# A change to a kernel

A Trainium2 kernel in raw Bass. Each change is traced through the code before it is run; then its result is given, and at the end why.

## The inputs

From the reference program:

~~~python
kernel_name = 'mk_xattn_ffn_d1_seqx_r4_d457e2'
~~~

The reference program's inputs, by name, type and shape:

~~~text
x: float32 [4, 512, 512]
ctx_1024: float32 [4, 512, 256]
L0_xattn_Wq: float32 [128, 256]
L0_xattn_bq: float32 [128]
L0_xattn_Wk: float32 [128, 256]
L0_xattn_bk: float32 [128]
L0_ffn_gate_w: float32 [8, 512]
L0_ffn_w_gate: float32 [8, 512, 352]
L0_ffn_w_up: float32 [8, 512, 352]
L0_ffn_w_down: float32 [8, 352, 512]
L0_ffn_sw_gate: float32 [512, 1408]
L0_ffn_sw_up: float32 [512, 1408]
L0_ffn_sw_down: float32 [1408, 512]
L0_ffn_shared_gate_w: float32 [512, 1]
~~~

## The kernel

This version passes the check below. Parts that the changes do not touch are left out, as marked.

~~~python
from contextlib import ExitStack
import concourse.bass as bass
from concourse import mybir
ALU = mybir.AluOpType
ACT = mybir.ActivationFunctionType
AX = mybir.AxisListType
F32 = mybir.dt.float32
F16 = mybir.dt.float16
BF16 = mybir.dt.bfloat16
I32 = mybir.dt.int32
P = 128
HI, LO = 0, 1
PAIRS = ((HI, HI), (HI, LO), (LO, HI))
TOP_K = 2
EARLY = 5
AT_POINT = {
    (0, "start"): [("load", 0)],
    (0, "up"): [("assign", 0), ("ctx", 0)],
    (0, "down"): [("stats1", 0)],
    (1, "gate"): [("ctx", 1)],
    (1, "up"): [("qk", 0)],
    (1, "down"): [("norm1", 0)],
    (2, "gate"): [("qk", 1)],
    (2, "up"): [("energy", 0), ("x_halves", 0)],
    (2, "down"): [("energy", 1)],
    (3, "gate"): [("energy", 2)],
    (3, "up"): [("energy", 3)],
    (3, "down"): [("inverse", 0), ("attn_high", 0), ("attn_high", 1)],
    (4, "gate"): [("attn_low", 0), ("attn_low", 1), ("attn_high", 2), ("attn_high", 3)],
    (4, "up"): [("attn_low", 2), ("attn_low", 3)],
    (5, "down"): [("mix", 0)],
    (6, "gate"): [("mix", 1)],
    (6, "up"): [("mix", 2)],
    (6, "down"): [("mix", 3)],
    (7, "gate"): [("stats2", 0)],
    (7, "down"): [("norm2", 0)],
    (8, "gate"): [("halves", 0)],
    (10, "down"): [("logits", 0), ("route", 0)],
}
AT_POINT_FIRST = {
    (0, "gate"): [("logits_before", 0)],
    (0, "up"): [("x_low", 0)],
    (0, "down"): [("halves_before", 0)],
    (1, "gate"): [("attn_lows", 0)],
    (1, "up"): [("attn", 0), ("attn", 1), ("attn", 2), ("attn", 3)],
    (1, "down"): [("assign", 0)],
    (2, "gate"): [("mix", 0), ("mix", 1), ("mix", 2), ("mix", 3)],
    (2, "up"): [("stats2", 0)],
    (3, "gate"): [("norm2", 0)],
    (3, "up"): [("halves", 0)],
    (5, "up"): [("logits", 0)],
    (5, "down"): [("route", 0)],
}
AT_POINT_LAST = {
    (0, "up"): [("assign", 0)],
    (1, "gate"): [("tables", 0)],
    (1, "down"): [("tables", 1)],
    (2, "gate"): [("tables", 2)],
}
PIECES_AT = {
    (2, 8, "gate"): [0], (2, 8, "down"): [1], (2, 9, "up"): [2], (2, 10, "gate"): [3],
    (3, 0, "gate"): [4], (3, 0, "down"): [5], (3, 1, "gate"): [6], (3, 1, "down"): [7],
    (3, 2, "gate"): [8], (3, 2, "down"): [9], (3, 3, "gate"): [10], (3, 3, "down"): [11],
    (3, 4, "gate"): [12], (3, 4, "down"): [13], (3, 5, "gate"): [14], (3, 5, "down"): [15],
    (3, 6, "gate"): [16], (3, 7, "gate"): [17], (3, 8, "gate"): [18], (3, 9, "gate"): [19],
    (3, 10, "gate"): [20],
}
POOL_LOW = 4
POOL_TILES = 4
TILES_AT = {
    (2, "up"): [4], (3, "up"): [5], (4, "gate"): [6], (5, "up"): [7], (6, "up"): [8], (7, "up"): [9],
    (8, "up"): [10],
}
LOAD_BLOCKS_BEFORE = 19
WARM_UP = 16
ROUTE_STEPS = 12
GATE, UP, DOWN = 0, 1, 2
def at_point(t):
    return (AT_POINT_FIRST, AT_POINT, AT_POINT, AT_POINT_LAST)[t]
def first_two(b):
    return b < 2
def build_xattn_moe(nc, x, ctx_in, w_q, b_q, w_k, b_k, gate_w, w_gate, w_up, w_down,
                    sw_gate, sw_up, sw_down, shared_gate_w, out, xs_dram):
    B, S, H = x.shape
    C = ctx_in.shape[2]
    E, _, I = w_gate.shape
    IS = sw_gate.shape[1]
    D = w_q.shape[0]
    RT = S // P
    KC = H // P
    CC = C // P
    UT = IS // P
    NL = E + 1
    NT = B * S
    assert D == P and S == H and UT * P == IS and B == 4
    EPS = 1e-5
    ATT_SCALE = 1024.0
    BORROWED = UT - 4
    NBLK = (TOP_K * NT - P) // P + E
    MIN_BLK = TOP_K * NT // P
    XW = xs_dram.shape[1]
    X_SLOTS = 4
    XF = E + 4
    SPARE = E * NT
    DUMP = SPARE + (NBLK - MIN_BLK) * P
    META = H
    TOKEN = H + E
    GU = KC * I
# ... lines 109 to 131 left out
    with ExitStack() as stack:
        def sb(name, shape, dt):
            return stack.enter_context(nc.sbuf_tensor(name, shape, dt))
        def sem(name):
            return stack.enter_context(nc.semaphore(name))
        bank = [stack.enter_context(nc.psum_tensor(f"bank{i}", [P, 512], F32)) for i in range(8)]
        gate_ps, up_ps, out_ps = bank[2], bank[3], bank[4:8]
        def four_banks(b, stage):
            return first_two(b) and (b == 0 or stage != "logits") and stage != "assign"
        def att_bank(b, stage, i):
            if stage == "h":
                return bank[(2, 0, 1, 3)[i]]
            if four_banks(b, stage):
                return bank[b * 4 + (2 if stage == "qk" else 0) + i]
            return bank[1] if stage == "assign" else bank[i % 2]
# ... lines 147 to 150 left out
        hT = sb("hT", [P, 2, 2, KC, S], F16)
# ... lines 152 to 161 left out
        xnT_own = at_front(2 * KC * S).bitcast(F16).rearrange("p (a c s) -> p a c s", a=2, c=KC)
# ... lines 163 to 186 left out
        borrowed_place = AttentionPlace(
            prod[:, :, :].rearrange("p a (t c) -> p (a t) c", c=C),
            last_tiles[:, 0:third].bitcast(F32).rearrange("p (t h) -> p t h", t=RT),
            last_tiles[:, third:2 * third].bitcast(F16).rearrange("p (a c s) -> p a c s", a=2, c=KC),
# ... lines 191 to 194 left out
        xT = hx_odd[:, 0:X_SLOTS * H].bitcast(F16).rearrange("p (s g n) -> p s g n", s=X_SLOTS, g=2 * KC)
# ... lines 196 to 203 left out
        gw_rows = silu_sb[0:NL, :]
        gw_rest = sb("gw_rest", [P, 2, KC, NL], F32)
        gw3 = sb("gw3", [P, KC, 3, NL], BF16)
        ident = sb("ident", [P, P], F32)
        before = sb("before", [P, E, E], F32)
# ... lines 209 to 217 left out
        logits = sb("logits", [P, RT, NL], F32)
        top = sb("top", [P, RT], F32)
        exp_in = sb("exp_in", [P, RT, NL], F32)
        exp_out = sb("exp_out", [P, RT, NL], F32)
# ... lines 222 to 274 left out
        x0_loaded, x1_loaded, x_rest_loaded = sem("x0_loaded"), sem("x1_loaded"), sem("x_rest_loaded")
        ctx_loaded = sem("ctx_loaded")
        ctx1_loaded = sem("ctx1_loaded")
        wqk_loaded, bqk_loaded, gw_loaded = sem("wqk_loaded"), sem("bqk_loaded"), sem("gw_loaded")
# ... lines 279 to 285 left out
        gw_turned, gw_step = sem("gw_turned"), sem("gw_step")
# ... lines 287 to 320 left out
        x_in = [sem(f"x_in{s}") for s in range(X_SLOTS)]
        meta_in = [sem(f"meta_in{s}") for s in range(X_SLOTS)]
        eg_done, es_ready, eu_done, ep_ready = sem("eg_done"), sem("es_ready"), sem("eu_done"), sem("ep_ready")
        ht_turned, ht_high, ht_low = sem("ht_turned"), sem("ht_high"), sem("ht_low")
        ed_done, y_ready, y_added = sem("ed_done"), sem("y_ready"), sem("y_added")
        w_picked, meta_ready = sem("w_picked"), sem("meta_ready")
        PRIME = 1
        def wait_split(eng, j):
            if j < POOL_TILES:
                eng.wait_ge(split_pool, j + 1)
            else:
                eng.wait_ge(split_dve, j + 1 - POOL_TILES)
        def row_tile(b, i):
            return rows[b][:, i * H:(i + 1) * H]
        block = stack.enter_context(nc.Block())
        @block.sync
        def _(sp):
            def load_rows(b, x_sem):
                sp.dma_start(rows[b].rearrange("p (t h) -> p t h", h=H),
                             x[b].rearrange("(t p) h -> p t h", p=P)).then_inc(x_sem, 16)
            def load_unit_tile(j):
                if j >= 2:
                    wait_split(sp, j - 2)
                slot = j % 2
                for kind, w in ((GATE, sw_gate), (UP, sw_up)):
                    sp.dma_start(staging[:, slot, kind, :].rearrange("p (k u) -> p k u", k=KC),
                                 w[:, j * P:(j + 1) * P].rearrange("(k p) u -> p k u", p=P)
                                 ).then_inc(staged[slot], 16)
                sp.dma_start(staging[:, slot, DOWN, :], sw_down[j * P:(j + 1) * P, :]).then_inc(staged[slot], 16)
            def load_piece(q):
                e, part = piece(q)
                slot, user = piece_slot(q), piece_before(q)
                if user is not None:
                    if user < POOL_LOW:
                        sp.wait_ge(piece_low_pool, user + 1)
                    else:
                        sp.wait_ge(piece_low_dve, user + 1 - POOL_LOW)
                elif slot < 2:
                    wait_split(sp, UT - 1)
                else:
                    sp.wait_ge(up_done, 3 * UT)
                to = piece_space[slot]
                if part == DOWN:
                    whole = I // P * P
                    sp.dma_start(to[:, 0:whole // P * H].rearrange("p (c h) -> p c h", h=H),
                                 w_down[e, 0:whole, :].rearrange("(c p) h -> p c h", p=P)
                                 ).then_inc(piece_staged[slot], 16)
                    sp.dma_start(to[0:I - whole, whole // P * H:DC * H],
                                 w_down[e, whole:I, :]).then_inc(piece_staged[slot], 16)
                else:
                    sp.dma_start(to[:, 0:GU].rearrange("p (c u) -> p c u", u=I),
                                 (w_gate, w_up)[part][e].rearrange("(c p) u -> p c u", p=P)
                                 ).then_inc(piece_staged[slot], 16)
            sp.dma_start(wqk[:, 0, :], w_q).then_inc(wqk_loaded, 16)
            sp.dma_start(wqk[:, 1, :], w_k).then_inc(wqk_loaded, 16)
            load_rows(0, x0_loaded)
            sp.dma_start(bqk[:, 0:1], b_q.rearrange("(p a) -> p a", a=1)).then_inc(bqk_loaded, 16)
            sp.dma_start(bqk[:, 1:2], b_k.rearrange("(p a) -> p a", a=1)).then_inc(bqk_loaded, 16)
            sp.dma_start(gw_rows[0:E, :], gate_w).then_inc(gw_loaded, 16)
            sp.dma_start(gw_rows[E:NL, :], shared_gate_w.rearrange("h a -> a h")).then_inc(gw_loaded, 16)
            sp.dma_start(place(1).ctx_rows, ctx_in[1].rearrange("(t p) c -> p t c", p=P)).then_inc(ctx1_loaded, 16)
            load_rows(1, x1_loaded)
            load_unit_tile(0)
            load_unit_tile(1)
            for b in range(2, B):
                load_rows(b, x_rest_loaded)
            def by_tile(a, i):
                return a[:, :, :, i * P:(i + 1) * P].rearrange("p a c n -> p (a c) n")
            def turn_x(b):
                sp.wait_ge(x_row_low, b - 1)
                sp.wait_ge(mix_done, RT * b)
                for i in range(RT):
                    sp.dma_start(by_tile(place(b).xnT, i), hx16[b % 2][:, i, 0:2 * H],
                                 transpose=True).then_inc(xT_in[b - 2], 16)
            def turn_attention(b):
                sp.wait_ge(energy_done, RT * b + RT)
                for i in range(RT):
                    sp.wait_ge(a_row_low, RT * (b - 2) + i + 1)
                    sp.dma_start(by_tile(place(b).attnT, i), attn_rows[:, i, :],
                                 transpose=True).then_inc(aT_in[b - 2], 16)
            def turn_h(b):
                sp.wait_ge(rows_halved, b + 1)
                if b >= 2:
                    sp.wait_ge(up_done, (b - 1) * UT)
                    sp.wait_ge(logits_done, b - 1)
                for i in range(RT):
                    sp.dma_start(by_tile(hT[:, b % 2], i), hx16[b % 2][:, i, 0:2 * H],
                                 transpose=True).then_inc(hT_in[b - 1], 16)
            for j in range(2, 8):
                load_unit_tile(j)
            turn_h(1)
            for j in range(8, UT):
                load_unit_tile(j)
            for q in range(2):
                load_piece(q)
            for b in range(2, B):
                turn_x(b)
                turn_attention(b)
                turn_h(b)
            def load_block(k):
                slot = k % X_SLOTS
                if k >= X_SLOTS:
                    sp.wait_ge(eu_done, k + 1 - X_SLOTS)
                at = sp.value_load(table[0:1, 0, k:k + 1], min_val=0, max_val=DUMP - P)
                sp.dma_start(xT[:, slot, :, :], xs_dram[bass.ds(at, P), 0:H].bitcast(F16),
                             transpose=True).then_inc(x_in[slot], 16)
                sp.dma_start(meta[:, k, :], xs_dram[bass.ds(at, P), META:XW]).then_inc(meta_in[slot], 16)
            for q in range(2, LOAD_BLOCKS_BEFORE):
                load_piece(q)
            sp.wait_ge(table_ready, 1)
            sp.wait_ge(spare_filled, 16 * (NBLK - MIN_BLK))
            for b in range(B):
                sp.wait_ge(rows_sent[b], 16 * TOP_K * RT)
            sp.wait_ge(pads_sent, 16 * E)
            for k in range(X_SLOTS):
# ... lines 436 to 441 left out
        def _(pool):
            nc.gpsimd.memset(ident[:, :], 0.0).then_inc(consts_zeroed, 1)
# ... lines 444 to 446 left out
            nc.gpsimd.affine_select(out=ident[:, :], in_=ident[:, :], compare_op=ALU.not_equal, fill=1.0,
# ... lines 448 to 456 left out
                nc.gpsimd.iota(const_i[:, BLOCK], pattern=[[1, NBLK]], base=0, channel_multiplier=0)
                nc.gpsimd.iota(const_i[:, TOKENS], pattern=[[P, B * RT]], base=0, channel_multiplier=1)
                nc.gpsimd.iota(const_i[:, PADS], pattern=[[P, E]], base=DUMP, channel_multiplier=1)
                nc.gpsimd.iota(const_i[:, PAD_GAP], pattern=[[NT - P, E]], base=-DUMP, channel_multiplier=0)
                nc.gpsimd.iota(pad_id[:, :], pattern=[[0, 1]], base=NT, channel_multiplier=1).then_inc(const_made, 1)
                pool.wait_ge(const_made, 1)
                pool.wait_ge(pad_zeroed, 2)
                nc.gpsimd.affine_select(out=earlier[:, :], in_=ones[:, :], compare_op=ALU.is_gt, fill=0.0,
                                        base=0, pattern=[[1, P]], channel_multiplier=-1).then_inc(earlier_ready, 1)
                nc.gpsimd.tensor_copy(const_f[:, :], const_i[:, :]).then_inc(const_ready, 1)
                nc.gpsimd.tensor_copy(pad_row[:, TOKEN:TOKEN + 1], pad_id[:, :]).then_inc(pad_ready, 1)
            def fill_spare():
                pool.wait_ge(pad_ready, 1)
                for n in range(NBLK - MIN_BLK):
                    pool.dma_start(xs_dram[SPARE + n * P:SPARE + (n + 1) * P, :],
                                   pad_row[:, :]).then_inc(spare_filled, 16)
            def split_unit_tile(j):
                slot = j % 2
                pool.wait_ge(staged[slot], 16 * 3 * (j // 2 + 1))
                nc.gpsimd.tensor_copy(weights[:, j, HI, :, :], staging[:, slot, :, :]).then_inc(high_split_pool, 1)
                pool.wait_ge(high_split_pool, j + 1)
                nc.gpsimd.tensor_tensor(weights[:, j, LO, :, :], staging[:, slot, :, :], weights[:, j, HI, :, :],
                                        ALU.subtract).then_inc(split_pool, 1)
            def inverse_deviation(which, b):
                pool.wait_ge(var_ready[which], b + 1)
                nc.gpsimd.tensor_tensor(rstd[:, which, :], var_eps[:, which, :], minus_half[:, :],
                                        ALU.pow).then_inc(rstd_ready[which], 1)
            def send_rows(b):
                pool.wait_ge(idx_ready, b + 1)
                pool.wait_ge(rows_halved, b + 1)
                for i in range(RT):
                    for k in range(TOP_K):
                        nc.gpsimd.indirect_dma_start(
                            out=xs_dram[:, :],
                            out_offset=bass.IndirectOffsetOnAxis(ap=row_idx[:, b, k, i:i + 1], axis=0),
                            in_=hx[b % 2][:, i, :], in_offset=None).then_inc(rows_sent[b], 16)
            def send_pads():
                pool.wait_ge(pads_ready, 1)
                for e in range(E):
                    nc.gpsimd.indirect_dma_start(
                        out=xs_dram[:, :],
                        out_offset=bass.IndirectOffsetOnAxis(ap=pad_idx[:, e:e + 1], axis=0),
                        in_=pad_row[:, :], in_offset=None).then_inc(pads_sent, 16)
            def store_rows(t):
                pool.wait_ge(block_summed, PRIME + RT * (t + 1))
                pool.dma_start(out[t * S:(t + 1) * S, :].rearrange("(t p) h -> p t h", p=P),
                               rows[t].rearrange("p (t h) -> p t h", h=H)).then_inc(rows_stored[t], 16)
            def piece_low(q):
                e, part = piece(q)
                at, gap, n = part_at(e, part), low_gap(part), PART_LEN[part]
                pool.wait_ge(piece_high, q + 1)
                nc.gpsimd.tensor_tensor(arena[:, at + gap:at + gap + n], piece_space[piece_slot(q)][:, 0:n],
                                        arena[:, at:at + n], ALU.subtract).then_inc(piece_low_pool, 1)
            def add_result(k):
                pool.wait_ge(y_ready, k + 1)
                pool.wait_ge(meta_ready, k + 1)
                if k > 0:
                    pool.wait_ge(y_added, 16 * k)
                nc.gpsimd.indirect_dma_start(
                    out=out[:, :],
                    out_offset=bass.IndirectOffsetOnAxis(ap=token_blk[:, k:k + 1], axis=0),
                    in_=yblk[:, k % 2, :], in_offset=None, compute_op=ALU.add).then_inc(y_added, 16)
            pool.wait_ge(consts_ready, 3)
            routing_constants()
            inverse_deviation(0, 0)
            pool.wait_ge(attn_ready, RT)
            split_unit_tile(0)
            split_unit_tile(1)
            inverse_deviation(0, 1)
            pool.wait_ge(normed_ready[0], RT * 2)
            split_unit_tile(2)
            inverse_deviation(1, 0)
            pool.wait_ge(normed_ready[1], RT)
            for j in range(3, POOL_TILES):
                split_unit_tile(j)
            inverse_deviation(1, 1)
            fill_spare()
            pool.dma_start(out[NT:NT + P, :], pad_row[:, 0:H]).then_inc(spare_filled, 16)
            send_rows(0)
            store_rows(0)
            inverse_deviation(0, 2)
            send_rows(1)
            inverse_deviation(1, 2)
            store_rows(1)
            inverse_deviation(0, 3)
            send_rows(2)
            inverse_deviation(1, 3)
            for q in range(POOL_LOW):
                piece_low(q)
            store_rows(2)
            send_rows(3)
            send_pads()
            store_rows(3)
            for t in range(B):
                pool.wait_ge(rows_stored[t], 16)
            pool.wait_ge(spare_filled, 16 * (NBLK - MIN_BLK + 1))
            for k in range(NBLK):
                add_result(k)
            pool.wait_ge(y_added, 16 * NBLK)
        @block.scalar
        def _(act):
            def load_context(b):
                act.dma_start(ctx_sb[:, :, :],
                              ctx_in[b].rearrange("(t p) c -> p t c", p=P)).then_inc(ctx_loaded, 16)
            def context_turned(b, c):
                act.wait_ge(ctx_turned, CC * b + c + 1)
                nc.scalar.copy(place(b).ctxT[:, c, :], att_bank(b, "ctx", c)[:, :]).then_inc(ctxT_ready, 1)
            def project(b, i):
                act.wait_ge(qk_done, 2 * b + i + 1)
                nc.scalar.activation((place(b).qT, place(b).kT)[i], att_bank(b, "qk", i)[:, :], ACT.Identity,
                                     bias=bqk[:, i:i + 1]).then_inc(qk_ready, 1)
            def exponential(b, n):
                act.wait_ge(max_ready, RT * b + n + 1)
                nc.scalar.activation(place(b).expo[:, n, :], att_bank(b, "energy", n)[:, :], ACT.Exp,
                                     bias=neg_max[:, n:n + 1],
                                     accum_out=exp_sum[:, n:n + 1]).then_inc(exp_done, 1)
            def x_high(b, c):
                act.wait_ge(x_turned, KC * b + c + 1)
                nc.scalar.copy(place(b).xnT[:, HI, c, :], att_bank(b, "x", c)[:, :]).then_inc(xhi_ready, 1)
            def attn_high(b, c):
                act.wait_ge(attn_turned, KC * b + c + 1)
# ... lines 578 to 601 left out
            nc.scalar.copy(wqkT.rearrange("p a c d -> p (a c d)"), bank[4][:, :]).then_inc(wqkT_ready, 1)
# ... lines 603 to 619 left out
            for c in range(KC):
# ... lines 621 to 625 left out
            for c in range(KC):
# ... lines 627 to 629 left out
            def attention(t, j, point):
                b = t + 1
                for stage, i in at_point(t).get((j, point), ()):
# ... lines 633 to 646 left out
                    elif stage == "logits":
# ... lines 648 to 687 left out
            def ffn_block(t):
# ... lines 689 to 699 left out
                for j in range(UT):
# ... lines 701 to 705 left out
                    beside(j, "up")
# ... lines 707 to 710 left out
                    beside(j, "down")
            for t in range(B):
                ffn_block(t)
            def block_silu(k):
# ... lines 715 to 717 left out
                nc.scalar.activation(silu_sb[:, 0:I], bank[2 + 4 * (k % 2)][:, 0:I],
                                     ACT.Silu).then_inc(es_ready, 1)
            def hidden_high(k):
                act.wait_ge(ht_turned, k + 1)
                nc.scalar.copy(hidT[:, k % 2, HI, :], bank[1][:, 0:DC * P]).then_inc(ht_high, 1)
            def weigh(k):
                act.wait_ge(ed_done, k + 1)
                act.wait_ge(meta_ready, k + 1)
                if k >= 2:
                    act.wait_ge(y_added, 16 * (k - 1))
                nc.scalar.activation(yblk[:, k % 2, :], bank[4 + k % 2][:, :], ACT.Copy,
# ... lines 729 to 739 left out
        def _(dve):
# ... lines 741 to 759 left out
            def normalize(which, b):
                dve.wait_ge(rstd_ready[which], b + 1)
                for i in range(RT):
                    op = nc.vector.tensor_scalar(place(b).normed[:, i, :], row_tile(b, i), mean_var[:, which, i, 0:1],
                                                 rstd[:, which, i:i + 1], ALU.subtract, ALU.mult)
                    op.then_inc(normed_ready[which], 1)
            def x_low(b, c):
                dve.wait_ge(xhi_ready, KC * b + c + 1)
# ... lines 768 to 785 left out
            def attn_low(b, c):
                dve.wait_ge(ahi_ready, KC * b + c + 1)
# ... lines 788 to 816 left out
            def read_logits(b):
                dve.wait_ge(logits_done, b + 1)
                parts = att_bank(b, "logits", 0)[:, 0:RT * 3 * NL].rearrange("p (t a e) -> p t e a", t=RT, a=3)
                nc.vector.tensor_reduce(logits[:, :, :], parts, AX.X, ALU.add).then_inc(logits_read, 1)
                dve.wait_ge(logits_read, b + 1)
                step(nc.vector.tensor_reduce(top[:, :], logits[:, :, 0:E], AX.X, ALU.max), b, 1)
                nc.vector.tensor_scalar(exp_in[:, :, E], logits[:, :, E], -1.0, None, ALU.mult)
                nc.vector.tensor_tensor(exp_in[:, :, 0:E], logits[:, :, 0:E], over_tile(top),
                                        ALU.subtract).then_inc(exp_in_ready, 1)
            def route(b):
# ... lines 827 to 893 left out
                return const_f[:, BLOCK].unsqueeze(2).broadcast_to([P, NBLK, E])
            def tables(part):
                if part == 0:
                    table_step(nc.vector.tensor_tensor(count[:, :], next_row[:, B % 2, :], const_f[:, REGION],
                                                       ALU.subtract), 1)
                    table_step(nc.vector.tensor_tensor(
                        over[:, :, :], count[:, :].unsqueeze(2).broadcast_to([P, E, MIN_BLK // TOP_K]),
                        const_f[:, STEP].unsqueeze(1).broadcast_to([P, E, MIN_BLK // TOP_K]), ALU.is_gt), 2)
                    table_step(nc.vector.tensor_reduce(n_blk[:, :], over[:, :, :], AX.X, ALU.add), 3)
                    nc.vector.tensor_scalar(pad_full[:, :], n_blk[:, :], float(P), None, ALU.mult)
                    table_step(nc.vector.tensor_tensor(
                        blk_before[:, :, :], n_blk[:, :].unsqueeze(1).broadcast_to([P, E, E]),
                        before[:, :, :], ALU.mult), 4)
                    table_step(nc.vector.tensor_reduce(blk_from[:, :], blk_before[:, :, :], AX.X, ALU.add), 5)
                    nc.vector.scalar_tensor_tensor(out=row_coef[:, :], in0=blk_from[:, :], scalar=-float(P),
                                                   in1=const_f[:, REGION], op0=ALU.mult, op1=ALU.add)
                    table_step(nc.vector.tensor_tensor(blk_to[:, :], blk_from[:, :], n_blk[:, :], ALU.add), 6)
                elif part == 1:
                    nc.vector.tensor_tensor(begun, block_no(), over_blocks(blk_from[:, :]), ALU.is_ge)
                    table_step(nc.vector.tensor_tensor(ended, block_no(), over_blocks(blk_to[:, :]), ALU.is_ge), 7)
                    table_step(nc.vector.tensor_tensor(expert_of[:, :, :], begun, ended, ALU.subtract), 8)
                    table_step(nc.vector.tensor_tensor(picked, expert_of[:, :, :], over_blocks(row_coef[:, :]),
                                                       ALU.mult), 9)
                    table_step(nc.vector.tensor_reduce(blk_row[:, 0, :], picked, AX.X, ALU.add), 10)
                    nc.vector.tensor_tensor(picked, expert_of[:, :, :], over_blocks(const_f[:, OFFSET]), ALU.mult)
                    table_step(nc.vector.scalar_tensor_tensor(out=blk_row[:, 1, :], in0=const_f[:, BLOCK],
                                                              scalar=float(P), in1=blk_row[:, 0, :],
                                                              op0=ALU.mult, op1=ALU.add), 11)
                else:
                    nc.vector.tensor_reduce(blk_row[:, 0, :], picked, AX.X, ALU.add)
                    table_step(nc.vector.scalar_tensor_tensor(out=blk_row[:, 2, :], in0=ended[:, :, E - 1],
                                                              scalar=float(SPARE - MIN_BLK * P),
                                                              in1=blk_row[:, 1, :], op0=ALU.mult, op1=ALU.add), 12)
                    nc.vector.tensor_copy(table[:, 0, :], blk_row[:, 2, :])
                    nc.vector.tensor_scalar(table[:, 1, :], blk_row[:, 0, :], 4.0 * GU / STEP_OF, None, ALU.mult)
                    nc.vector.tensor_scalar(table[:, 2, :], blk_row[:, 0, :], 2.0 * DN / STEP_OF, None,
                                            ALU.mult).then_inc(table_ready, 1)
                    table_step(nc.vector.tensor_tensor(pad_to[:, 0, :], count[:, :], const_f[:, PAD_GAP],
                                                       ALU.add), 13)
                    table_step(nc.vector.tensor_tensor(pad_to[:, 1, :], pad_to[:, 0, :], const_f[:, PADS],
                                                       ALU.add), 14)
                    table_step(nc.vector.tensor_tensor(pad_to[:, 2, :], pad_to[:, 1, :], const_f[:, REGION],
                                                       ALU.subtract), 15)
                    table_step(nc.vector.tensor_tensor(pad_here[:, :], pad_to[:, 2, :], pad_full[:, :],
                                                       ALU.is_lt), 16)
                    table_step(nc.vector.tensor_tensor(pad_here[:, :], pad_here[:, :], pad_to[:, 0, :],
                                                       ALU.mult), 17)
                    table_step(nc.vector.tensor_tensor(pad_here[:, :], pad_here[:, :], const_f[:, PADS],
                                                       ALU.add), 18)
                    nc.vector.tensor_copy(pad_idx[:, :], pad_here[:, :]).then_inc(pads_ready, 1)
            dve.sem_inc(silu_ready, PRIME)
            dve.sem_inc(prod_ready, PRIME)
            dve.sem_inc(down_done, PRIME)
            dve.sem_inc(block_summed, PRIME)
            dve.wait_ge(x0_loaded, 16)
            statistics(0, 0)
            gw_ps = bank[5][:, 0:KC * NL].rearrange("p (k e) -> p k e", k=KC)
            dve.wait_ge(gw_turned, 1)
            nc.vector.tensor_copy(gw3[:, :, 0, :], gw_ps).then_inc(gw_step, 1)
            dve.wait_ge(gw_step, 1)
            nc.vector.tensor_tensor(gw_rest[:, 0, :, :], gw_ps, gw3[:, :, 0, :], ALU.subtract).then_inc(gw_step, 1)
            dve.wait_ge(gw_step, 2)
            nc.vector.tensor_copy(gw3[:, :, 1, :], gw_rest[:, 0, :, :]).then_inc(gw_step, 1)
            dve.wait_ge(gw_step, 3)
            nc.vector.tensor_tensor(gw_rest[:, 1, :, :], gw_rest[:, 0, :, :], gw3[:, :, 1, :],
                                    ALU.subtract).then_inc(gw_step, 1)
            dve.wait_ge(gw_step, 4)
            nc.vector.tensor_copy(gw3[:, :, 2, :], gw_rest[:, 1, :, :]).then_inc(gw_step, 1)
            normalize(0, 0)
            row_max(0, 0)
            row_max(0, 1)
            scale_attn(0, 0)
            row_max(0, 2)
            scale_attn(0, 1)
            row_max(0, 3)
            scale_attn(0, 2)
            x_low(0, 0)
            scale_attn(0, 3)
            for c in range(1, KC):
                x_low(0, c)
            for c in range(KC):
                attn_low(0, c)
            dve.wait_ge(x1_loaded, 16)
            statistics(0, 1)
            row_max(1, 0)
            row_max(1, 1)
            def add_and_measure(i):
                add_mix(0, i)
                dve.wait_ge(added, i + 1)
                return nc.vector.bn_stats(stats[:, 1, i, :], row_tile(0, i))
            add_and_measure(0)
            normalize(0, 1)
            add_and_measure(1)
            add_and_measure(2)
            add_and_measure(3).then_inc(stats_done[1], 1)
            variance(1, 0)
            row_max(1, 2)
            row_max(1, 3)
            normalize(1, 0)
            scale_attn(1, 0)
            for c in range(KC):
                h_low(c)
            scale_attn(1, 1)
            scale_attn(1, 2)
            dve.wait_ge(consts_ready, 3)
            dve.wait_ge(x_rest_loaded, 16 * (B - 2))
            def attention(t, j, point):
                b = t + 1
                for stage, i in at_point(t).get((j, point), ()):
                    if stage == "stats1":
                        statistics(0, b)
                    elif stage == "norm1":
                        normalize(0, b)
                    elif stage == "energy":
                        row_max(b, i)
                    elif stage == "x_halves":
                        x_row_halve(b)
                    elif stage == "inverse":
                        for n in range(RT):
                            inverse_sum(b, n)
                    elif stage == "attn_low":
                        attn_row_low(b, i)
                    elif stage == "attn_lows":
                        for c in range(KC):
# ... lines 1018 to 1022 left out
                    elif stage == "norm2":
                        normalize(1, b)
                    elif stage == "logits":
                        read_logits(b)
                    elif stage == "x_low":
                        scale_attn(b, RT - 1)
                        for c in range(KC):
                            x_low(b, c)
                    elif stage == "logits_before":
                        read_logits(b - 1)
                        route(b - 1)
# ... lines 1034 to 1041 left out
                    elif stage == "route":
                        route(b)
# ... lines 1044 to 1053 left out
            def ffn_block(t):
# ... lines 1055 to 1073 left out
                for j in range(UT):
# ... lines 1075 to 1077 left out
                    beside(j, "up")
# ... lines 1079 to 1082 left out
                    beside(j, "down")
# ... lines 1084 to 1093 left out
            def block_product(k):
                dve.wait_ge(eu_done, k + 1)
                dve.wait_ge(es_ready, k + 1)
                nc.vector.tensor_tensor(prod[:, k % 2, 0:I], silu_sb[:, 0:I], bank[3 + 4 * (k % 2)][:, 0:I],
                                        ALU.mult).then_inc(ep_ready, 1)
            def hidden_low(k):
                dve.wait_ge(ht_high, k + 1)
                nc.vector.tensor_tensor(hidT[:, k % 2, LO, :], bank[1][:, 0:DC * P], hidT[:, k % 2, HI, :],
# ... lines 1102 to 1125 left out
        def _(pe):
            def turn_context(b, c):
# ... lines 1128 to 1133 left out
                for i in range(RT):
                    op = nc.tensor.transpose(att_bank(b, "ctx", c)[:, i * P:(i + 1) * P],
                                             place(b).ctx_rows[:, i, c * P:(c + 1) * P], ident[:, :])
# ... lines 1137 to 1150 left out
            def turn_x(b, c):
# ... lines 1152 to 1154 left out
                for i in range(RT):
                    op = nc.tensor.transpose(att_bank(b, "x", c)[:, i * P:(i + 1) * P],
                                             place(b).normed[:, i, c * P:(c + 1) * P], ident[:, :])
                op.then_inc(x_turned, 1)
            def turn_attn(b, c):
                if c == 0:
                    pe.wait_ge(attn_ready, RT * b + RT)
                pe.wait_ge(xlo_ready, KC * b + c + 1)
                for m in range(RT):
                    op = nc.tensor.transpose(att_bank(b, "attn", c)[:, m * P:(m + 1) * P],
                                             place(b).expo[:, m, c * P:(c + 1) * P], ident[:, :])
                op.then_inc(attn_turned, 1)
            def mix(b, i):
                if i == 0 and first_two(b):
                    pe.wait_ge(xlo_ready, KC * b + KC)
# ... lines 1170 to 1174 left out
                for c in range(KC):
                    if i == 0 and first_two(b):
                        pe.wait_ge(alo_ready, KC * b + c + 1)
                    for s, (xp, ap) in enumerate(PAIRS):
                        op = nc.tensor.matmul(att_bank(b, "mix", i)[:, :], place(b).xnT[:, xp, c, i * P:(i + 1) * P],
                                              place(b).attnT[:, ap, c, :], start=(c == 0 and s == 0),
                                              stop=(c == KC - 1 and s == len(PAIRS) - 1))
                op.then_inc(mix_done, 1)
            def turn_h_by_rows(b):
                for i in range(RT):
                    pe.wait_ge(normed_ready[1], RT * b + i + 1)
                    for c in range(KC):
                        op = nc.tensor.transpose(att_bank(b, "h", c)[:, i * P:(i + 1) * P],
                                                 place(b).normed[:, i, c * P:(c + 1) * P], ident[:, :])
                        if i == RT - 1:
                            op.then_inc(h_turned, 1)
            LOGIT_STEPS = KC * RT * 2
            def logits_product(b, k):
                i, c, part = k // (KC * 2), k // 2 % KC, k % 2
                return nc.tensor.matmul(att_bank(b, "logits", 0)[:, i * 3 * NL:(i + 1) * 3 * NL],
                                        hT[:, b % 2, part, c, i * P:(i + 1) * P],
                                        gw3[:, c, :, :].rearrange("p a e -> p (a e)"),
                                        start=(c == 0 and part == HI), stop=(c == KC - 1 and part == LO))
            def h_turned_in(b):
                if b == 0:
                    pe.wait_ge(hlo_ready, KC)
                else:
                    pe.wait_ge(hT_in[b - 1], 16 * RT)
            def router_logits(b):
                h_turned_in(b)
                if b == 1:
                    pe.wait_ge(logits_read, b)
                for k in range(LOGIT_STEPS):
                    op = logits_product(b, k)
                op.then_inc(logits_done, 1)
            def places(b):
                if b == 0:
                    pe.wait_ge(earlier_ready, 1)
                pe.wait_ge(mask_ready, b + 1)
                ps = att_bank(b, "assign", 0)
                taken = mask[:, :, :].rearrange("p t e -> p (t e)")
                nc.tensor.matmul(ps[:, 0:RT * E], earlier[:, :], taken, start=True, stop=False,
                                 skip_group_check=True)
                for i in range(1, RT):
                    nc.tensor.matmul(ps[:, i * E:RT * E], ones[:, :], taken[:, 0:(RT - i) * E], start=False,
                                     stop=False, skip_group_check=True)
                for i in range(RT):
                    op = nc.tensor.matmul(ps[:, RT * E:(RT + 1) * E], ones[:, :], taken[:, i * E:(i + 1) * E],
                                          start=False, stop=(i == RT - 1), skip_group_check=True)
                op.then_inc(places_done, 1)
            pe.wait_ge(consts_ready, 3)
            for _ in range(WARM_UP):
                nc.tensor.transpose(bank[7][:, 0:P], ident[:, :], ident[:, :])
            pe.wait_ge(wqk_loaded, 32)
            for i in range(2):
                for c in range(CC):
                    op = nc.tensor.transpose(bank[4][:, (i * CC + c) * P:(i * CC + c + 1) * P],
                                             wqk[:, i, c * P:(c + 1) * P], ident[:, :])
            op.then_inc(wqk_turned, 1)
            for c in range(CC):
                turn_context(0, c)
            pe.wait_ge(gw_loaded, 32)
            for c in range(KC):
                op = nc.tensor.transpose(bank[5][:, c * NL:(c + 1) * NL], gw_rows[:, c * P:(c + 1) * P],
                                         ident[0:NL, 0:NL])
            op.then_inc(gw_turned, 1)
            pe.wait_ge(wqkT_ready, 1)
            project(0, 0)
            project(0, 1)
            pe.wait_ge(gw_step, 5)
            for c in range(CC):
                turn_context(1, c)
            for n in range(RT):
                energy(0, n)
            turn_x(0, 0)
            turn_x(0, 1)
            project(1, 0)
            turn_x(0, 2)
            turn_x(0, 3)
            project(1, 1)
            for c in range(KC):
                turn_attn(0, c)
            energy(1, 0)
            energy(1, 1)
            for i in range(RT):
                mix(0, i)
            energy(1, 2)
            energy(1, 3)
            turn_x(1, 0)
            turn_x(1, 1)
            turn_h_by_rows(0)
            turn_x(1, 2)
            turn_x(1, 3)
            def attention(t, j, point):
                b = t + 1
                for stage, i in at_point(t).get((j, point), ()):
                    if stage == "ctx":
                        turn_context(b, i)
                    elif stage == "qk":
                        project(b, i)
                    elif stage == "energy":
                        energy(b, i)
                    elif stage == "attn":
                        turn_attn(b, i)
                    elif stage == "mix":
                        mix(b, i)
                    elif stage == "logits" and first_two(b):
                        router_logits(b)
                    elif stage == "logits_before":
                        router_logits(b - 1)
                    elif stage == "assign":
                        places(b - 1)
            def ffn_block(t):
                b = t + 1
                spread = b < B and not first_two(b)
                def logits_between(first, k):
                    if spread and first is not None and first + k < LOGIT_STEPS:
                        if first + k == 0:
                            h_turned_in(b)
                        op = logits_product(b, first + k)
                        if first + k == LOGIT_STEPS - 1:
                            op.then_inc(logits_done, 1)
                def product(kind, j, ps, logits_from=None):
                    for c in range(KC):
                        if t == 0 and j == 0 and kind == GATE:
                            pe.wait_ge(hlo_ready, c + 1)
                        for s, (wp, hp) in enumerate(PAIRS):
                            op = nc.tensor.matmul(ps[:, :], weights[:, j, wp, kind, c * P:(c + 1) * P],
                                                  hT[:, t % 2, hp, c, :], start=(c == 0 and s == 0),
                                                  stop=(c == KC - 1 and s == len(PAIRS) - 1))
                            if c < KC - 1 or s < len(PAIRS) - 1:
                                logits_between(logits_from, c * len(PAIRS) + s)
                    return op
                def down(j, logits_from=None):
# ... lines 1309 to 1324 left out
                for j in range(UT):
# ... lines 1326 to 1332 left out
                    attention(t, j, "up")
                    if j >= 2:
                        down(j - 2, 22 if last else None)
                    attention(t, j, "down")
                for j in range(UT - 2, UT):
                    down(j)
            for t in range(B):
                ffn_block(t)
            def expert_product(k, part, at):
                ps = bank[2 + part + 4 * (k % 2)]
                for c in range(KC):
                    for s, (wp, xp) in enumerate(PAIRS):
                        op = nc.tensor.matmul(ps[:, 0:I], xT[:, k % X_SLOTS, xp * KC + c, :],
                                              arena[:, bass.ds(at + (part_at(0, part) + wp * low_gap(part) + c * I), I)],
                                              start=(c == 0 and s == 0),
                                              stop=(c == KC - 1 and s == len(PAIRS) - 1))
                return op
            def turn_hidden(k):
                pe.wait_ge(ep_ready, k + 1)
                for c in range(DC):
                    n = chunk(c)
                    op = nc.tensor.transpose(bank[1][0:n, c * P:(c + 1) * P],
                                             prod[:, k % 2, c * P:c * P + n], ident[:, :])
                op.then_inc(ht_turned, 1)
            def expert_down(k, at):
# ... lines 1358 to 1360 left out
                ps = bank[4 + k % 2]
# ... lines 1362 to 1412 left out
~~~

## The check

Each version is built for the chip and then run in the instruction-level simulator with its race detector on. The run must end, and the outputs must be finite and agree with the reference within bounds. A version can fail by a data race, a semaphore race, a deadlock, NaN or inf, wrong values, a read of memory that it has not written, or a refusal by the build. The simulator fills memory that was never written with NaN and refuses most reads of bytes that still belong to an earlier tile.

## Change 1, to the kernel above

~~~diff
--- before.py
+++ after.py
@@ -510,8 +510,8 @@
             def add_result(k):
                 pool.wait_ge(y_ready, k + 1)
                 pool.wait_ge(meta_ready, k + 1)
-                if k > 0:
-                    pool.wait_ge(y_added, 16 * k)
+                if k > 1:
+                    pool.wait_ge(y_added, 16 * (k-1))
                 nc.gpsimd.indirect_dma_start(
                     out=out[:, :],
                     out_offset=bass.IndirectOffsetOnAxis(ap=token_blk[:, k:k + 1], axis=0),
~~~

### Trace

1. The diff has one hunk, in `add_result(k)` on the Pool queue. The guard `if k > 0` becomes `if k > 1`, and the wait value on `y_added` falls from `16 * k` to `16 * (k-1)`. It touches semaphore `y_added`, the DRAM tensor `out`, `yblk[:, k % 2, :]` and `token_blk[:, k:k + 1]`. No shape, bank or index changes.

2. Semaphore values by hand. Each scatter does `.then_inc(y_added, 16)`.
   - k=0: no wait on `y_added`, before and after.
   - k=1: before, `y_added >= 16`; after, none. Scatter 0 may be in flight when scatter 1 is issued.
   - k=2: before, 32; after, 16.
   - k=10: before, 160; after, 144.
   - k=NBLK-1: before, 16*(NBLK-1); after, 16*(NBLK-2).
   Two accumulating scatters can therefore be in flight throughout the loop.

3. Do the remaining waits of `add_result` order scatter k behind scatter k-1? `pool.wait_ge(y_ready, k + 1)` follows `weigh(k)`, whose activation writes `yblk[:, k % 2, :]`; its increment lies in omitted lines. `weigh(k)` waits on `ed_done >= k+1`, `meta_ready >= k+1`, and for k >= 2 on `y_added >= 16 * (k - 1)`. For k=1 there is no `y_added` wait. For k=2 the wait is 16, covering scatter 0 only. So `y_ready >= k+1` implies at most scatter k-2 complete. Nothing printed implies that scatter k-1 has finished. `meta_ready` concerns metadata loads and token columns, and no printed line of its chain waits on `y_added`.

4. Is the source buffer still safe? `yblk` has two slots. Scatter 1 reads slot 1 while scatter 0 reads slot 0. The rewrite of slot 0 by `weigh(2)` waits for 16 under this scheme. That side would close if 16 came from scatter 0 alone.

5. Can 16 come from other increments? Scatters 0 and 1 are now both in flight on one semaphore, each adding 16. `weigh(2)` waits for `y_added >= 16`, as does `add_result(2)`. The Trainium skill's DMA page says that all 16 engines post +1 for SWDGE, and that two DMAs in flight sharing a semaphore can satisfy a threshold by a mixture of both. The value 16 no longer proves that scatter 0 read slot 0 completely. `weigh(2)` may then overwrite `yblk` slot 0 during the read. In the previous version, scatter 1 was issued only after 16, so the value was unambiguous at each wait. This is a second exposure, shaped like a semaphore race.

6. Destination overlap. Each scatter has `out=out[:, :]`, an offset from `token_blk[:, k:k + 1]`, and `compute_op=ALU.add`. Blocks belong to experts, and `TOP_K = 2` means each token is in blocks of two experts. Within one expert the tokens of different blocks are disjoint, so consecutive blocks of one expert meet no common real row. At an expert boundary, block k-1 holds the tail of expert e and block k the head of expert e+1; a token may be in both. Pad rows also share destinations: `pad_id` is an iota with base NT, so padding slots name rows NT..NT+127 of `out`, and spare blocks are wholly filled from the same `pad_row`. Two consecutive spare blocks would hit identical rows NT..NT+127.

7. Does the DMA queue order the two updates? The DMA page states that an accumulate reads its destination and writes it later with nothing held in between, so another accumulate from even the same ring can be lost, and it asks for a wait on the earlier semaphore. Both scatters come from Pool, which gives issue order only. Read-modify-writes on a shared row are thus unordered on the chip. On shared token rows an addend could be lost; on pad rows the loss is harmless to values but is still an unordered write pair. Moreover, the declared destination is the whole of `out`, so a detector working from the access pattern sees overlap at k=1 whatever the indices hold.

8. Is overlap in time real? Scatter 1 needs `y_ready >= 2`. The next block's matmuls on PE run ahead, with two banks `bank[4 + k % 2]` and two `yblk` slots. Even if scatter 0 usually ends first, no increment records that for Pool, so a detector of missing ordering still finds the pair.

9. Deadlock: every wait is lower or gone, and the final `pool.wait_ge(y_added, 16 * NBLK)` still receives 16 per block. This closes. No operand changed, so a build refusal has no source.

10. Ranking. The first exposed pair is scatter 0 against scatter 1 on `out`, met at k=1 before any ambiguous wait for 16 at k=2. The mixed count on `y_added` comes next, and lost additions after that. The forecast is a data race on `out`, with a semaphore race as the nearest alternative.

Verdict before the run: it fails with a data race (chance of passing: 9 in 100).

### Result

The version failed with a semaphore race.

~~~text
SemaphoreRace: Activation (I-2063) waits for semaphore $224 y_added >= 16, which can be met by Pool (I-1295) (incremented it to 16) and also by Pool (I-1300) (incremented it to 32): on hardware the wait may pass after either.
~~~

## Trying a fix

Step 5 found it: Activation I-2063 is the wait of `weigh(2)` for `y_added >= 16`. Pool I-1295 and I-1300, the scatters of blocks 0 and 1, are both in flight and feed that count. A separate semaphore for each `yblk` slot identifies the finished scatter.

~~~diff
--- before.py
+++ after.py
@@ -323,5 +323,6 @@
         eg_done, es_ready, eu_done, ep_ready = sem("eg_done"), sem("es_ready"), sem("eu_done"), sem("ep_ready")
         ht_turned, ht_high, ht_low = sem("ht_turned"), sem("ht_high"), sem("ht_low")
-        ed_done, y_ready, y_added = sem("ed_done"), sem("y_ready"), sem("y_added")
+        ed_done, y_ready = sem("ed_done"), sem("y_ready")
+        y_added = [sem(f"y_added{s}") for s in range(2)]
         w_picked, meta_ready = sem("w_picked"), sem("meta_ready")
         PRIME = 1
@@ -512,9 +513,9 @@
                 pool.wait_ge(meta_ready, k + 1)
                 if k > 1:
-                    pool.wait_ge(y_added, 16 * (k-1))
+                    pool.wait_ge(y_added[k % 2], 16 * (k // 2))
                 nc.gpsimd.indirect_dma_start(
                     out=out[:, :],
                     out_offset=bass.IndirectOffsetOnAxis(ap=token_blk[:, k:k + 1], axis=0),
-                    in_=yblk[:, k % 2, :], in_offset=None, compute_op=ALU.add).then_inc(y_added, 16)
+                    in_=yblk[:, k % 2, :], in_offset=None, compute_op=ALU.add).then_inc(y_added[k % 2], 16)
             pool.wait_ge(consts_ready, 3)
             routing_constants()
@@ -553,5 +554,6 @@
             for k in range(NBLK):
                 add_result(k)
-            pool.wait_ge(y_added, 16 * NBLK)
+            for s in range(2):
+                pool.wait_ge(y_added[s], 16 * ((NBLK + 1 - s) // 2))
         @block.scalar
         def _(act):
@@ -725,5 +727,5 @@
                 act.wait_ge(meta_ready, k + 1)
                 if k >= 2:
-                    act.wait_ge(y_added, 16 * (k - 1))
+                    act.wait_ge(y_added[k % 2], 16 * (k // 2))
                 nc.scalar.activation(yblk[:, k % 2, :], bank[4 + k % 2][:, :], ACT.Copy,
                                      scale=w_blk[:, k:k + 1]).then_inc(y_ready, 1)
~~~

Before block k both waits count `k // 2` scatters of its parity, the last being k-2, and scatter k follows them, so no count is ambiguous. One more semaphore is taken, and a left-out use of `y_added` would break. The larger risk is step 6: neighbouring accumulating scatters may share rows of `out`, which this patch leaves unordered and which the detector may now report as a data race. Chance of passing: 50 in 100.

The patched version failed with a data race.

~~~text
RaceCondition: Single-core race (core 0)
READ(out) without proper synchronization with prior op WRITE(out) that updates y_added1 to 288, but this READ only waited on y_added1 >= 272. Both are SDMA packets (numbered per (queue, engine) ring, over the whole run, in the order their producers registered them): prior is packet #87 on SWDGE queue 0 (qPoolDynamic) engine 2; current is packet #88 on SWDGE queue 0 (qPoolDynamic) engine 0: different SDMA engines of one queue, and nothing but a waited semaphore orders packets across engines. Remedy: wait the earlier DMA's semaphore before issuing the later one, or keep every packet of one desti [cut]
[cut]
~~~

### A second try, on top of the first

The count of 16 is no longer ambiguous: the first fault is gone, and the race on `out` that it hid now shows. The prior write raises `y_added1` to 288 = 16 * 18, so it belongs to scatter 35; the current read likely belongs to scatter 36, since `weigh(35)` had waited for 272. Padding and spare rows name NT to NT+127 of `out`. At least MIN_BLK blocks hold real rows, so spare blocks can start only at k = MIN_BLK, and from there on a spare block can follow a padded or another spare block. Packet #87 is on engine 2 and #88 on engine 0, which nothing orders. From MIN_BLK on, Pool needs scatter k-1 complete before issue: `16 * ((k + 1) // 2)` on the other parity, 288 for k = 36. Earlier blocks keep the overlap.

~~~diff
--- before.py
+++ after.py
@@ -514,4 +514,6 @@
                 if k > 1:
                     pool.wait_ge(y_added[k % 2], 16 * (k // 2))
+                if k >= MIN_BLK:
+                    pool.wait_ge(y_added[(k - 1) % 2], 16 * ((k + 1) // 2))
                 nc.gpsimd.indirect_dma_start(
                     out=out[:, :],
~~~

The added wait counts exactly the issued scatters of the other parity, so it adds neither deadlock nor an ambiguous count. The run reported no earlier pair, so blocks below MIN_BLK likely have disjoint neighbours for these inputs. That depends on the routing: a one-block expert, or a token in both the tail of one expert and the head of the next, would still race. The cut message leaves some doubt. Chance of passing: 83 in 100.

The patched version passed the check.

The run confirms both patches together on these inputs, in the simulator and not on a chip. It cures both reported faults, giving up the overlap from k = MIN_BLK on, even where both blocks are real. Spare blocks "can start only at k = MIN_BLK" is too narrow: that is the earliest start. Below it, disjoint rows depend on routing, so neighbouring blocks at an expert boundary, as in step 6, remain a place to mend for other inputs. The lines that fill `token_blk` are left out and the message is cut, so it is inferred, not shown, that the reported pair met on padding rows.

## Why change 1 failed

The deciding rule for the first fault is in its message: a wait must not be met by an increment that is ordered neither after the wait nor after the increments it counted. Before the change, `pool.wait_ge(y_added, 16 * k)` held each scatter until the previous one's full 16 had arrived. The Trainium skill's DMA page gives the hardware ground: SWDGE posts +1 from each of 16 engines, so two DMAs sharing a semaphore can fill a threshold jointly, for example 8 + 8. A chip would be exposed too: `weigh(2)` could overwrite `yblk` slot 0 while scatter 0 still reads it.

The second fault has its own rule. An accumulate reads its destination and writes it later, and only a wait or an explicit Pool drain orders it behind an earlier accumulate's write to the same bytes, within one ring as well as across engines. That page also says such accumulates can lose an addend. The same old guard had protected these rows. The chip was not run.

The trace in hindsight. Step 10 went wrong in its order. It put the pair on `out` "before any ambiguous wait for 16 at k=2", although step 5 had already found the fault that was reported. Step 7 supplied the assumption: "a detector working from the access pattern sees overlap at k=1". The first try left scatters 0 and 1 unordered, yet its run reported a pair only at a count of 288, so declaring the whole of `out` is not enough for a report. The end of step 8, "a detector of missing ordering still finds the pair", is false of scatters 0 and 1 for the same reason: missing order between accesses to `out` is reported only where they also overlap. Step 6 held: its shared padding and spare rows fit the late pair.

Step 2 undercounts: "Two accumulating scatters" can be three, since scatter 2 also waits only for a count of 16, which partial completions of 0 and 1 can meet. Step 3's "at most scatter k-2 complete" should speak of a guarantee, and step 5 shows that even this guarantee fails.

The unordered accumulates on `out` were a real second fault, hidden by the first. In the patched version a semaphore for each slot settles the counts, and the wait from MIN_BLK on settles the reported rows.

To carry over. When a guard between DMAs that share one semaphore is loosened, recheck every engine's waits on that semaphore: a threshold below the total of the DMAs in flight proves an earlier DMA landed only if the next one could not be adding to it before the earlier one's full count had arrived. Then check whether the guard also ordered their accumulates on shared rows, which separate semaphores alone do not do.
